# A change to a kernel

A Trainium2 kernel in Tile for eight cores. Each change is traced through the code before it is run; then its result is given, and at the end why.

## The inputs

From the reference program:

~~~python
kernel_name = 'mk_decoder_preln_d1_seqx_r4_80fc40'
~~~

The reference program's inputs, by name, type and shape, before any split over the cores:

~~~text
x: bfloat16 [8, 256, 512]
ctx_512: bfloat16 [8, 256, 128]
L0_attn_Wq: bfloat16 [512, 512]
L0_attn_Wkv: bfloat16 [512, 256]
L0_attn_Wo: bfloat16 [512, 512]
L0_attn_bo: bfloat16 [512]
L0_ffn_gate_w: bfloat16 [32, 512]
L0_ffn_gate_bias: bfloat16 [32]
L0_ffn_w1: bfloat16 [32, 512, 256]
L0_ffn_w2: bfloat16 [32, 256, 512]
L0_ffn_w3: bfloat16 [32, 512, 256]
L0_ffn_shared_gate: bfloat16 [512, 512]
L0_ffn_shared_up: bfloat16 [512, 512]
L0_ffn_shared_down: bfloat16 [512, 512]
~~~

## The kernel

This version passes the check below. Lines that stand in the diff are not repeated here, as marked.

~~~python
import ml_dtypes
import numpy as np
import concourse.bass as bass
from concourse import mybir
F32 = mybir.dt.float32
F16 = mybir.dt.float16
BF = mybir.dt.bfloat16
I32 = mybir.dt.int32
AF = mybir.ActivationFunctionType
ALU = mybir.AluOpType
AX = mybir.AxisListType
ET = mybir.EngineType
ALL8 = [list(range(8))]
MESH = ("core_a", "core_b", "hbm")
EPS = 1e-5
WARM = 40
def input_shard_spec():
    return {
        "x": (MESH, None, None),
        "ctx_512": (MESH, None, None),
        "L0_ffn_w1": (MESH, None, None),
        "L0_ffn_w2": (MESH, None, None),
        "L0_ffn_w3": (MESH, None, None),
    }
def _alibi_table():
    slopes = (2.0 ** -0.5) ** np.arange(1, 17)
    p = np.arange(128)
    keys = [128 + p, np.where(p < 64, 192 + p, p), 64 + p]
    t = np.zeros((128, 2, 2, 2, 2, 3, 64), np.float32)
    for s in range(3):
        q = 64 * (s + 1) + np.arange(64)
        d = np.abs(keys[s][:, None] - q[None, :])
        for h in range(16):
            g, j = h // 4, h % 4
            v = np.where(d > 64, np.exp(-slopes[h] * (d - 65.0)), 0.0)
            t[:, g // 2, j // 2, j % 2, g % 2, s, :] = v
    return t.reshape(128, -1).astype(np.float16)
def _const16():
# ... lines 39 to 46 stand in the diff
    rsel[:64] = (p[:64, None] % 16) == (p[None, :] % 16)
    bdiag = np.zeros((128, 32))
    bdiag[:64] = (p[:64, None] // 16) == (np.arange(32)[None, :] // 8)
    dsel = (p[:, None] // 16) == np.arange(8)[None, :]
    parts = [ident, tri, iota256, tok, iota16, iota8, rsel, bdiag, dsel]
    offs, o = [], 0
    for a in parts:
        offs.append((o, o + a.shape[1]))
        o += a.shape[1]
    return np.concatenate(parts, 1).astype(np.float16), offs
def kernel(tc, ins, outs):
    nc = tc.nc
    out = outs[0]
    c16_np, offs = _const16()
    c16_d = nc.inline_tensor(c16_np, name="c16_tab")
    ali_d = nc.inline_tensor(_alibi_table(), name="alibi_tab")
# ... lines 63 to 70 stand in the diff
        def S(shape, dt, name, pool=sb, **kw):
            return pool.tile(shape, dt, name=name, **kw)
        def P1(dt=F32, shape=None):
            ncnt[0] += 1
            return ps.tile(shape or [128, 512], dt, name=f"s1_{ncnt[0]}", tag="s1", bufs=4)
        def P2(dt=F32, shape=None):
            ncnt[0] += 1
            return ps.tile(shape or [128, 2, 512], dt, name=f"s2_{ncnt[0]}", tag="s2", bufs=2)
        mm = nc.tensor.matmul
        V, A, G = nc.vector, nc.scalar, nc.gpsimd
        x_sb = S([128, 2, 512], BF, "x_sb")
# ... lines 82 to 99 stand in the diff
        nc.sync.dma_start(out=bo[:], in_=ins["L0_attn_bo"][:].unsqueeze(0))
        gw = S([32, 512], BF, "gw")
        nc.sync.dma_start(out=gw[:], in_=ins["L0_ffn_gate_w"][:, :])
        gb16 = S([128, 32], BF, "gb16")
        nc.sync.dma_start(out=gb16[:], in_=ins["L0_ffn_gate_bias"][:].partition_broadcast(128))
        pid = nc.sync.partition_id()
        toff = S([128, 1], F32, "toff")
        nc.sync.dma_start(out=toff[:], in_=off_d[bass.ds(pid, 1), :].squeeze(0).partition_broadcast(128))
        wsg = S([128, 4, 512], BF, "wsg")
        wsu = S([128, 4, 512], BF, "wsu")
        wsd = S([128, 4, 512], BF, "wsd")
        for t, k in ((wsg, "L0_ffn_shared_gate"), (wsu, "L0_ffn_shared_up"), (wsd, "L0_ffn_shared_down")):
            nc.sync.dma_start(out=t[:], in_=ins[k][:, :].rearrange("(k p) n -> p k n", p=128))
        w13 = S([128, 2, 4, 4, 256], BF, "w13", tag="big")
        w1, w3 = w13[:, 0], w13[:, 1]
        w2 = S([128, 4, 2, 512], BF, "w2")
        nc.sync.dma_start(out=w1, in_=ins["L0_ffn_w1"][:, :, :].rearrange("e (k p) f -> p e k f", p=128))
        nc.sync.dma_start(out=w3, in_=ins["L0_ffn_w3"][:, :, :].rearrange("e (k p) f -> p e k f", p=128))
        nc.sync.dma_start(out=w2[:], in_=ins["L0_ffn_w2"][:, :, :].rearrange("e (k p) h -> p e k h", p=128))
        def cc(i):
            return c16[:, offs[i][0]:offs[i][1]]
        id16, tri, iota256, tokid, iota16, iota8, rsel, bdiag, dsel = [cc(i) for i in range(9)]
        idf = cf[:, 0:128]
        cte = cf[:, 128:160]
        one16 = S([128, 128], F16, "one16")
# ... lines 125 to 135 stand in the diff
            mm(wps[:, 0:128], lhsT=one16[:], rhs=one16[:], start=True, stop=True)
        xT = S([128, 4, 256], BF, "xT", tag="t2a")
        tp = P1(BF, [128, 4, 256])
# ... lines 139 to 177 stand in the diff
        cw = S([128, 2], F32, "cw")
# ... lines 179 to 235 stand in the diff
                (2, lo, 1, hi), (2, hi, 0, hi), (3, lo, 0, hi), (3, hi, 1, lo))):
            A.activation(out=va[dp, s, :, 0:32], in_=vps[sp, a, :].rearrange("p (g d) -> p g d", d=32), func=AF.Copy,
                         scale=r1[sp, a:a + 1])
        on = S([128, 2, 512], F16, "on", tag="t2b")
        rec1 = S([128, 2, 16], F32, "rec1")
        pts = {}
        for gp in range(2):
            for jp in range(2):
                t = P2()
                for jj in range(2):
                    j = 2 * jp + jj
                    rr = slice(32 * j, 32 * j + 32)
                    for gl in range(2):
                        g = 2 * gp + gl
                        for s in range(3):
                            c0 = (gl * 3 + s) * 64
                            mm(t[:, jj, c0:c0 + 64], lhsT=kT[rr, g, 64 * s:64 * s + 128], rhs=qT[rr, g, 64 * (s + 1):64 * (s + 2)],
                               start=True, stop=True)
                pe = S([128, 2, 2, 3, 64], F16, f"pe{gp}{jp}")
# ... lines 255 to 423 stand in the diff
        V.reciprocal(out=ws[:], in_=ws[:])
        wg16 = S([128, 2, 32], F16, "wg16")
        V.tensor_tensor(out=wg16[:], in0=wgt[:], in1=ws[:].unsqueeze(2).to_broadcast([128, 2, 32]), op=ALU.mult)
        aw = S([128, 8, 2, 32], F16, "aw")
# ... lines 428 to 433 stand in the diff
                for k in range(4):
                    mm(dst[:, f, :], lhsT=w[:, k, f * 128:(f + 1) * 128], rhs=hT[:, k, :], start=k == 0, stop=k == 3)
        th = S([128, 4, 256], F32, "th", tag="t4f")
        A.activation(out=th[:], in_=sg[:], func=AF.Tanh, scale=0.5)
        V.scalar_tensor_tensor(out=th[:], in0=th[:], scalar=1.0, in1=sg[:], op0=ALU.add, op1=ALU.mult)
        sT = S([128, 4, 256], BF, "sT", tag="t2d")
        V.scalar_tensor_tensor(out=sT[:], in0=th[:], scalar=0.5, in1=su[:], op0=ALU.mult, op1=ALU.mult)
        pidv = nc.vector.partition_id()
        mo = S([128, 16, 4], BF, "mo")
        V.tensor_copy(out=mo[:], in_=am[:].rearrange("p r a e -> p (r a) e")[:, :, bass.ds(pidv * 4, 4)])
        wo_ = S([128, 16, 4], F16, "wo_")
        V.tensor_copy(out=wo_[:], in_=aw[:].rearrange("p r a e -> p (r a) e")[:, :, bass.ds(pidv * 4, 4)])
        pe_ps = P1(F32, [128, 16, 4])
        mm(pe_ps[:], lhsT=tri, rhs=mo[:], start=True, stop=False)
        for c in range(15):
            mm(pe_ps[:, c + 1:16, :], lhsT=one16[:], rhs=mo[:, c:c + 1, :].to_broadcast([128, 15 - c, 4]),
               start=False, stop=c == 14)
        posi = S([128, 16, 4], I32, "posi")
        V.scalar_tensor_tensor(out=posi[:], in0=mo[:], scalar=-1024.0, in1=pe_ps[:], op0=ALU.mult, op1=ALU.add)
        plo, phi = S([128, 16, 4], I32, "plo"), S([128, 16, 4], I32, "phi")
        V.tensor_scalar(out=plo[:], in0=posi[:], scalar1=15, scalar2=None, op0=ALU.bitwise_and)
        V.tensor_scalar(out=phi[:], in0=posi[:], scalar1=4, scalar2=None, op0=ALU.arith_shift_right)
        oa = S([128, 16, 4, 16], F16, "oa", tag="t2e")
        obt = S([128, 16, 4, 8], F16, "obt")
        obv = S([128, 16, 2, 32], F16, "obv")
        V.tensor_tensor(out=oa[:], in0=plo[:].unsqueeze(3).to_broadcast([128, 16, 4, 16]),
                        in1=iota16.unsqueeze(1).unsqueeze(1).to_broadcast([128, 16, 4, 16]), op=ALU.is_equal)
        V.tensor_tensor(out=obt[:], in0=phi[:].unsqueeze(3).to_broadcast([128, 16, 4, 8]),
                        in1=iota8.unsqueeze(1).unsqueeze(1).to_broadcast([128, 16, 4, 8]), op=ALU.is_equal)
        V.tensor_tensor(out=obv[:, :, 0, :], in0=obt[:].rearrange("p c e j -> p c (e j)"),
                        in1=tokid.unsqueeze(2).to_broadcast([128, 16, 32]), op=ALU.mult)
        V.tensor_tensor(out=obv[:, :, 1, :].rearrange("p c (e j) -> p c e j", j=8), in0=obt[:],
                        in1=wo_[:].unsqueeze(3).to_broadcast([128, 16, 4, 8]), op=ALU.mult)
        ip = P1(F32, [128, 64])
        for c in range(16):
            mm(ip[0:64, :], lhsT=oa[:, c].rearrange("p e r -> p (e r)"), rhs=obv[:, c].rearrange("p t j -> p (t j)"),
               start=c == 0, stop=c == 15)
        im = S([64, 2, 32], F16, "im")
        V.tensor_tensor(out=im[:], in0=ip[0:64, :].rearrange("p (t j) -> p t j", t=2),
                        in1=bdiag[0:64, :].unsqueeze(1).to_broadcast([64, 2, 32]), op=ALU.mult)
        ip2 = P1(F32, [128, 8, 8])
        mm(ip2[:], lhsT=rsel[0:64, :], rhs=im[:].rearrange("p t j -> p (t j)"), start=True, stop=True)
        isel = S([128, 8, 8], F32, "isel")
        V.tensor_tensor(out=isel[:], in0=ip2[:], in1=dsel.unsqueeze(1).to_broadcast([128, 8, 8]), op=ALU.mult)
        isum = S([128, 8], F32, "isum")
        V.tensor_reduce(out=isum[:], in_=isel[:], axis=AX.X, op=ALU.add)
        gidx = S([128, 4], I32, "gidx")
# ... lines 481 to 487 stand in the diff
            ci.remote_dma_broadcast_einops(gall[:], isum[:, 0:4], remote_sem=ci.sems[0], repeat="R p e -> S p R e")
# ... lines 489 to 498 stand in the diff
                mm(acc[c][:], lhsT=sT[:, f, c * 128:(c + 1) * 128], rhs=wsd[:, f, :], start=f == 0, stop=False)
        oball = [S([128, 8, 512], BF, f"oball{e}") for e in range(4)]
        obm = [S([128, 512], BF, f"obm{e}") for e in range(4)]
        with tc.collective(replica_groups=ALL8, shared_outs=[t[:] for t in oball], sems=4, stream="o") as c3:
            for e in range(4):
                tp = P1(F16, [128, 4, 128])
                for k in range(4):
                    nc.tensor.transpose(tp[:, k, :], xg[e][:, k * 128:(k + 1) * 128], id16)
                xgT = S([128, 4, 128], F16, "xgT", wk)
                V.tensor_copy(out=xgT[:], in_=tp[:])
                hp = P2(F32, [128, 2, 2, 128])
                for i, w in enumerate((w1, w3)):
                    for f in range(2):
                        for k in range(4):
                            mm(hp[:, i, f, :], lhsT=w[:, e, k, f * 128:(f + 1) * 128], rhs=xgT[:, k, :], start=k == 0, stop=k == 3)
                tt = S([128, 2, 128], F32, "tt", wk)
                A.activation(out=tt[:], in_=hp[:, 0], func=AF.Tanh, scale=0.5)
                V.scalar_tensor_tensor(out=tt[:], in0=tt[:], scalar=1.0, in1=hp[:, 0], op0=ALU.add, op1=ALU.mult)
                hd = S([128, 2, 128], BF, "hd", wk)
                V.scalar_tensor_tensor(out=hd[:], in0=tt[:], scalar=0.5, in1=hp[:, 1], op0=ALU.mult, op1=ALU.mult)
                yp = P2()
                for f in range(2):
# ... lines 521 to 526 stand in the diff
            for c in range(2):
                for r in range(8):
                    mm(acc[c][:], lhsT=ohT[:, e, r, c * 128:(c + 1) * 128], rhs=oball[e][:, r, :], start=False, stop=e == 3 and r == 7)
        fo = S([128, 2, 512], BF, "fo")
        for c in range(2):
            V.tensor_tensor(out=fo[:, c, :], in0=acc[c][:], in1=x2[:, c, :], op=ALU.add)
        fall = S([128, 8, 2, 512], BF, "fall", tag="big")
        with tc.collective(replica_groups=ALL8, shared_outs=[fall[:]], sems=1, stream="f") as c4:
            c4.remote_dma_broadcast_einops(fall[:], fo[:], remote_sem=c4.sems[0], repeat="R p a f -> S p R a f")
            c4.wait_inc(c4.sems[0], 16, acquire=[fall[:]])
        for b in range(8):
            (nc.sync if b % 2 else nc.scalar).dma_start(out=out[b].rearrange("(a p) d -> p a d", p=128), in_=fall[:, b])
~~~

## The check

Each version is built for the chip and then run in the instruction-level simulator with its race detector on. The run must end, and the outputs must be finite and agree with the reference within bounds. A version can fail by a data race, a semaphore race, a deadlock, NaN or inf, wrong values, a read of memory that it has not written, or a refusal by the build. The simulator fills memory that was never written with NaN and refuses most reads of bytes that still belong to an earlier tile. Tile gives a tile its slot at its first write; tiles of one tag take their slots in the order in which the code first writes them, while other ready work may be reordered; a deadlock over slots is found when the kernel is built. The race detector takes semaphore waits and drains, with what follows from them, as order. Queue order serves between TensorE's matmuls and transposes, except in the row-tile case below; on another engine it does not order a compute instruction's write after an earlier compute instruction's read, whatever the distance. It also counts as data races, when nothing orders them, two engines on one PSUM bank and 32-partition quadrant, reads included; two matmuls from different row tiles of one tiling mode into one bank and quadrant; and two Pool instructions in which different Q7 cores both read or both write the same 16 partitions, the cores being counted from each operand's start partition. A wait on an engine's compute instruction covers its earlier compute instructions. Most reads of SBUF or PSUM bytes last written under another tensor's name are refused, padding included.

## Change 1, to the kernel above

~~~diff
--- before.py
+++ after.py
@@ -39,8 +39,9 @@
     p = np.arange(128)
     ident = np.eye(128)
     tri = (p[:, None] < p[None, :]).astype(np.float32)
-    iota256 = np.tile(np.arange(256)[None, :], (128, 1))
-    tok = p[:, None] + 128 * np.arange(16)[None, :] - 2047
+    iota256 = np.tile(np.concatenate([p, 1024 + p])[None, :], (128, 1))
+    c = np.arange(16)[None, :]
+    tok = p[:, None] + 128 * (c // 2) + 1024 * (c % 2) - 2047
     iota16 = np.tile(np.arange(16)[None, :], (128, 1))
     iota8 = np.tile(np.arange(8)[None, :] - 64, (128, 1))
     rsel = np.zeros((128, 128))
@@ -63,8 +64,9 @@
     cf_np = np.concatenate([np.eye(128), np.tile(1e-30 * np.arange(1, 33)[None, :], (128, 1))], 1).astype(np.float32)
     cf_d = nc.inline_tensor(cf_np, name="cf32_tab")
     idb_d = nc.inline_tensor(np.eye(128).astype(ml_dtypes.bfloat16), name="idb_tab")
-    off_d = nc.inline_tensor((2047.0 - 256.0 * np.arange(8)[:, None]).astype(np.float32), name="off_tab")
-    dx = nc.dram_tensor("x3_all", [8, 2, 128, 512], F16)
+    off_d = nc.inline_tensor((2047.0 - 128.0 * np.arange(8)[:, None]).astype(np.float32), name="off_tab")
+    dxa = nc.dram_tensor("x3_all", [2, 8, 128, 512], F16)
+    dx = [dxa[0], dxa[1]]
     with tc.sbuf_pool(name="sb", bufs=1) as sb, tc.sbuf_pool(name="wk", bufs=2) as wk, \
             tc.psum_pool(name="ps", bufs=1) as ps, tc.manual_schedule(engines={ET.PE}):
         ncnt = [0]
@@ -82,18 +84,18 @@
         nc.sync.dma_start(out=x_sb[:], in_=ins["x"][0].rearrange("(a p) d -> p a d", p=128))
         idb = S([128, 128], BF, "idb")
         nc.scalar.dma_start(out=idb[:], in_=idb_d[:])
+        wkv = S([128, 4, 256], BF, "wkv")
+        nc.sync.dma_start(out=wkv[:], in_=ins["L0_attn_Wkv"][:, :].rearrange("(k p) n -> p k n", p=128))
         wq = S([128, 4, 512], BF, "wq", tag="t4a")
         nc.sync.dma_start(out=wq[:], in_=ins["L0_attn_Wq"][:, :].rearrange("(k p) n -> p k n", p=128))
-        wkv = S([128, 4, 256], BF, "wkv")
-        nc.sync.dma_start(out=wkv[:], in_=ins["L0_attn_Wkv"][:, :].rearrange("(k p) n -> p k n", p=128))
+        cf = S([128, 160], F32, "cf")
+        nc.sync.dma_start(out=cf[:], in_=cf_d[:])
+        ali = S([128, 2, 2, 2, 2, 3, 64], F16, "ali")
+        nc.sync.dma_start(out=ali[:].rearrange("p a b c d e f -> p (a b c d e f)"), in_=ali_d[:])
         c16 = S([128, c16_np.shape[1]], F16, "c16")
         nc.sync.dma_start(out=c16[:], in_=c16_d[:])
-        cf = S([128, 160], F32, "cf")
-        nc.sync.dma_start(out=cf[:], in_=cf_d[:])
         ctx = S([128, 2, 128], BF, "ctx")
         nc.sync.dma_start(out=ctx[:], in_=ins["ctx_512"][0].rearrange("(a p) d -> p a d", p=128))
-        ali = S([128, 2, 2, 2, 2, 3, 64], F16, "ali")
-        nc.sync.dma_start(out=ali[:].rearrange("p a b c d e f -> p (a b c d e f)"), in_=ali_d[:])
         wo = S([128, 4, 512], BF, "wo", tag="t4f")
         nc.sync.dma_start(out=wo[:], in_=ins["L0_attn_Wo"][:, :].rearrange("(k p) n -> p k n", p=128))
         bo = S([1, 512], BF, "bo")
@@ -125,11 +127,17 @@
         V.memset(one16[:], 1.0)
         neghalf = S([128, 2], F32, "neghalf")
         V.memset(neghalf[:], -0.5)
-        def rstd_of(mv, name):
-            ve = S([128, 2], F32, name + "_ve")
-            V.tensor_scalar(out=ve[:], in0=mv[:, :, 1], scalar1=EPS, scalar2=None, op0=ALU.add)
-            r = S([128, 2], F32, name + "_r")
-            G.tensor_tensor(out=r[:], in0=ve[:], in1=neghalf[:], op=ALU.pow)
+        bm4 = S([128, 1], F32, "bm4")
+        V.memset(bm4[:], -4.0)
+        va = S([128, 4, 4, 33], F16, "va")
+        G.memset(va[:], 1.0)
+        vc = S([128, 2, 8, 17], BF, "vc")
+        G.memset(vc[:], 1.0)
+        def rstd_of(var, n, name):
+            ve = S([128, n], F32, name + "_ve")
+            V.tensor_scalar(out=ve[:], in0=var, scalar1=EPS, scalar2=None, op0=ALU.add)
+            r = S([128, n], F32, name + "_r")
+            G.tensor_tensor(out=r[:], in0=ve[:], in1=neghalf[:, 0:n], op=ALU.pow)
             return r
         wps = P1()
         for i in range(WARM):
@@ -139,39 +147,61 @@
         for k in range(4):
             for a in range(2):
                 nc.tensor.transpose(tp[:, k, a * 128:(a + 1) * 128], x_sb[:, a, k * 128:(k + 1) * 128], idb[:])
-        V.tensor_copy(out=xT[:, 0:2], in_=tp[:, 0:2])
-        A.copy(out=xT[:, 2:4], in_=tp[:, 2:4])
-        kTr = S([128, 8, 256], BF, "kTr")
-        ctxr = S([128, 2, 8, 8, 16], BF, "ctxr", tag="t4c")
-        for kc in range(2):
-            (V.tensor_copy if kc else A.copy)(
-                out=ctxr[:, kc], in_=ctx[:, kc].rearrange("p (g d) -> p g d", d=16).unsqueeze(2).to_broadcast([128, 8, 8, 16]))
-        for h in range(2):
-            tk = P1(BF, [128, 4, 256])
-            for gg in range(4):
-                g = 4 * h + gg
-                for kc in range(2):
-                    nc.tensor.transpose(
-                        tk[:, gg, kc * 128:(kc + 1) * 128],
-                        ctxr[:, kc, g].rearrange("p r d -> p (r d)"), idb[:])
-            (V.tensor_copy if h else A.copy)(out=kTr[:, 4 * h:4 * h + 4], in_=tk[:])
-        vc = S([128, 2, 8, 17], BF, "vc")
-        V.memset(vc[:], 1.0)
-        V.tensor_copy(out=vc[:, :, :, 0:16], in_=ctx[:].rearrange("p a (g d) -> p a g d", d=16))
+        A.copy(out=xT[:, 0:2], in_=tp[:, 0:2])
+        V.tensor_copy(out=xT[:, 2:4], in_=tp[:, 2:4])
         st1 = S([128, 2, 6], F32, "st1")
         mv1 = S([128, 2, 2], F32, "mv1")
         for a in range(2):
             V.bn_stats(out=st1[:, a, :], in_=x_sb[:, a, :])
         for a in range(2):
             V.bn_aggr(out=mv1[:, a, :], in_=st1[:, a, :])
-        r1 = rstd_of(mv1, "ln1")
+        r1 = rstd_of(mv1[:, :, 1], 2, "ln1")
         nmr = S([128, 2], F32, "nmr")
         V.scalar_tensor_tensor(out=nmr[:], in0=mv1[:, :, 0], scalar=-1.0, in1=r1[:], op0=ALU.mult, op1=ALU.mult)
+        wkr = S([128, 4, 4, 4, 32], BF, "wkr", tag="t4b")
+        V.tensor_copy(out=wkr[:], in_=wkv[:, :, 0:128].rearrange("p k (g d) -> p k g d", d=32).unsqueeze(3).to_broadcast([128, 4, 4, 4, 32]))
         sab = S([128, 2], F32, "sab")
         for a in range(2):
             junk = S([128, 512], BF, "junk", wk)
             A.activation(out=junk[:], in_=x_sb[:, a, :], func=AF.Abs, scale=r1[:, a:a + 1], bias=nmr[:, a:a + 1],
                          accum_out=sab[:, a:a + 1])
+        mps = P1()
+        for k in range(4):
+            mm(mps[0:1, 0:256], lhsT=one16[:, 0:1], rhs=xT[:, k, :], start=k == 0, stop=k == 3)
+        mrow = S([1, 256], F16, "mrow")
+        V.tensor_scalar(out=mrow[:], in0=mps[0:1, 0:256], scalar1=-1.0 / 512, scalar2=None, op0=ALU.mult)
+        cskv = S([1, 256], F16, "cskv")
+        cps = P1()
+        for k in range(4):
+            mm(cps[0:1, 0:256], lhsT=one16[:, 0:1], rhs=wkv[:, k, :], start=k == 0, stop=k == 3)
+        V.tensor_copy(out=cskv[:], in_=cps[0:1, 0:256])
+        ckr = S([1, 4, 4, 32], F16, "ckr")
+        V.tensor_copy(out=ckr[:], in_=cskv[:, 0:128].rearrange("p (g d) -> p g d", d=32).unsqueeze(2).to_broadcast([1, 4, 4, 32]))
+        kps = P2(F32, [128, 4, 256])
+        LV = slice(64, 256)
+        for g in range(4):
+            for k in range(4):
+                mm(kps[:, g, 0:192], lhsT=wkr[:, k, g].rearrange("p r d -> p (r d)"), rhs=xT[:, k, LV], start=k == 0, stop=False)
+            mm(kps[:, g, 0:192], lhsT=ckr[:, g].rearrange("p r d -> p (r d)"), rhs=mrow[:, LV], start=False, stop=True)
+        bcr = P1(F32, [128, 256])
+        for a in range(2):
+            mm(bcr[:, a * 128:(a + 1) * 128], lhsT=r1[:, a:a + 1].to_broadcast([128, 128]), rhs=idf, start=True, stop=True)
+        bc1 = S([128, 1, 256], F32, "bc1")
+        V.tensor_copy(out=bc1[:, 0, :], in_=bcr[:])
+        csq = S([1, 512], F16, "csq")
+        cps = P1()
+        for k in range(4):
+            mm(cps[0:1, :], lhsT=one16[:, 0:1], rhs=wq[:, k, :], start=k == 0, stop=k == 3)
+        A.copy(out=csq[:], in_=cps[0:1, :])
+        kT = S([128, 4, 256], F16, "kT", tag="t2e")
+        for b0, k0 in ((0, 64), (128, 0)):
+            V.tensor_tensor(out=kT[:, :, b0:b0 + 128], in0=kps[:, :, k0:k0 + 128],
+                            in1=bc1[:, :, 64 + k0:192 + k0].to_broadcast([128, 4, 128]), op=ALU.mult)
+        qps = P2(F32, [128, 4, 256])
+        for g in range(4):
+            for k in range(4):
+                mm(qps[:, g, 0:192], lhsT=wq[:, k, g * 128:(g + 1) * 128], rhs=xT[:, k, LV], start=k == 0, stop=False)
+            mm(qps[:, g, 0:192], lhsT=csq[:, g * 128:(g + 1) * 128], rhs=mrow[:, LV], start=False, stop=True)
         esb = S([128, 2], F32, "esb")
         A.activation(out=esb[:], in_=sab[:], func=AF.Exp, scale=-1.0)
         V.tensor_scalar(out=esb[:], in0=esb[:], scalar1=1.0, scalar2=None, op0=ALU.add)
@@ -179,57 +209,20 @@
         V.reciprocal(out=cw[:], in_=esb[:])
         qr = S([128, 2], F32, "qr")
         V.scalar_tensor_tensor(out=qr[:], in0=cw[:], scalar=float(32 ** -0.5), in1=r1[:], op0=ALU.mult, op1=ALU.mult)
-        mps = P1()
-        for k in range(4):
-            mm(mps[0:1, 0:256], lhsT=one16[:, 0:1], rhs=xT[:, k, :], start=k == 0, stop=k == 3)
-        mrow = S([1, 256], F16, "mrow")
-        A.activation(out=mrow[:], in_=mps[0:1, 0:256], func=AF.Copy, scale=-1.0 / 512)
-        csq = S([1, 512], F16, "csq")
-        cps = P1()
-        for k in range(4):
-            mm(cps[0:1, :], lhsT=one16[:, 0:1], rhs=wq[:, k, :], start=k == 0, stop=k == 3)
-        A.copy(out=csq[:], in_=cps[0:1, :])
-        cskv = S([1, 256], F16, "cskv")
-        cps = P1()
-        for k in range(4):
-            mm(cps[0:1, 0:256], lhsT=one16[:, 0:1], rhs=wkv[:, k, :], start=k == 0, stop=k == 3)
-        A.copy(out=cskv[:], in_=cps[0:1, 0:256])
-        qps = P2(F32, [128, 4, 256])
-        for g in range(4):
-            for k in range(4):
-                mm(qps[:, g, :], lhsT=wq[:, k, g * 128:(g + 1) * 128], rhs=xT[:, k, :], start=k == 0, stop=False)
-            mm(qps[:, g, :], lhsT=csq[:, g * 128:(g + 1) * 128], rhs=mrow[:], start=False, stop=True)
-        kps = P2(F32, [128, 4, 256])
-        wkr = S([128, 4, 4, 4, 32], BF, "wkr", tag="t4b")
-        V.tensor_copy(out=wkr[:], in_=wkv[:, :, 0:128].rearrange("p k (g d) -> p k g d", d=32).unsqueeze(3).to_broadcast([128, 4, 4, 4, 32]))
-        ckr = S([1, 4, 4, 32], F16, "ckr")
-        A.copy(out=ckr[:], in_=cskv[:, 0:128].rearrange("p (g d) -> p g d", d=32).unsqueeze(2).to_broadcast([1, 4, 4, 32]))
-        for g in range(4):
-            for k in range(4):
-                mm(kps[:, g, :], lhsT=wkr[:, k, g].rearrange("p r d -> p (r d)"), rhs=xT[:, k, :], start=k == 0, stop=False)
-            mm(kps[:, g, :], lhsT=ckr[:, g].rearrange("p r d -> p (r d)"), rhs=mrow[:], start=False, stop=True)
+        bcq = P1(F32, [128, 256])
+        for a in range(2):
+            mm(bcq[:, a * 128:(a + 1) * 128], lhsT=qr[:, a:a + 1].to_broadcast([128, 128]), rhs=idf, start=True, stop=True)
+        bc2 = S([128, 1, 256], F32, "bc2")
+        A.copy(out=bc2[:, 0, :], in_=bcq[:])
+        qT = S([128, 4, 256], F16, "qT", tag="t2d")
+        for hf in range(2):
+            V.tensor_tensor(out=qT[:, 2 * hf:2 * hf + 2, LV], in0=qps[:, 2 * hf:2 * hf + 2, 0:192],
+                            in1=bc2[:, :, LV].to_broadcast([128, 2, 192]), op=ALU.mult)
         vps = P1(F32, [128, 2, 128])
         for a in range(2):
             for k in range(4):
                 mm(vps[:, a, :], lhsT=xT[:, k, a * 128:(a + 1) * 128], rhs=wkv[:, k, 128:256], start=k == 0, stop=False)
             mm(vps[:, a, :], lhsT=mrow[:, a * 128:(a + 1) * 128], rhs=cskv[:, 128:256], start=False, stop=True)
-        bcp = P1(F32, [128, 2, 256])
-        for i, t in enumerate((qr, r1)):
-            for a in range(2):
-                mm(bcp[:, i, a * 128:(a + 1) * 128], lhsT=t[:, a:a + 1].to_broadcast([128, 128]), rhs=idf,
-                   start=True, stop=True)
-        bc = S([128, 2, 256], F32, "bc")
-        A.copy(out=bc[:], in_=bcp[:])
-        qT = S([128, 4, 256], F16, "qT", tag="t2d")
-        kT = S([128, 4, 256], F16, "kT", tag="t2e")
-        for hf in range(2):
-            V.tensor_tensor(out=qT[:, 2 * hf:2 * hf + 2], in0=qps[:, 2 * hf:2 * hf + 2],
-                            in1=bc[:, 0:1].to_broadcast([128, 2, 256]), op=ALU.mult)
-            for b0, k0 in ((0, 128), (128, 64)):
-                V.tensor_tensor(out=kT[:, 2 * hf:2 * hf + 2, b0:b0 + 128], in0=kps[:, 2 * hf:2 * hf + 2, k0:k0 + 128],
-                                in1=bc[:, 1:2, k0:k0 + 128].to_broadcast([128, 2, 128]), op=ALU.mult)
-        va = S([128, 4, 4, 33], F16, "va")
-        V.memset(va[:], 1.0)
         lo, hi = slice(0, 64), slice(64, 128)
         for i, (s, dp, a, sp) in enumerate((
                 (0, slice(0, 128), 0, slice(0, 128)), (1, slice(0, 128), 1, slice(0, 128)),
@@ -255,169 +248,234 @@
                 A.activation(out=pe[:].rearrange("p a b c d -> p a (b c d)"), in_=t[:, :, 0:384], func=AF.Exp)
                 V.tensor_tensor(out=pe[:], in0=pe[:], in1=ali[:, gp, jp], op=ALU.mult)
                 pts[gp, jp] = pe
-        for gp in range(2):
-            o0 = P1(F32, [128, 8, 33])
-            o1 = P1(F32, [128, 8, 33])
-            for gl in range(2):
-                g = 2 * gp + gl
-                for a in range(2):
-                    mm(o0[0:64, gl * 4:gl * 4 + 4, :], lhsT=one16[:, 0:64],
-                       rhs=va[:, a, g, :].unsqueeze(1).to_broadcast([128, 4, 33]), start=a == 0, stop=a == 1)
-                for j in range(4):
-                    pe = pts[gp, j // 2]
-                    for s, (o, pp) in enumerate(((o0, hi), (o1, lo), (o1, hi))):
-                        mm(o[pp, gl * 4 + j, :], lhsT=pe[:, j % 2, gl, s, :], rhs=va[:, s + 1, g, :], start=True, stop=True)
-            for a, o in enumerate((o0, o1)):
+        kTr = S([128, 8, 256], BF, "kTr")
+        ctxr = S([128, 2, 8, 8, 16], BF, "ctxr", tag="t4c")
+        for kc in range(2):
+            G.tensor_copy(out=ctxr[:, kc], in_=ctx[:, kc].rearrange("p (g d) -> p g d", d=16).unsqueeze(2).to_broadcast([128, 8, 8, 16]))
+        G.tensor_copy(out=vc[:, :, :, 0:16], in_=ctx[:].rearrange("p a (g d) -> p a g d", d=16))
+        def ctx_keys(h):
+            tk = P1(BF, [128, 4, 256])
+            for gg in range(4):
+                g = 4 * h + gg
+                for kc in range(2):
+                    nc.tensor.transpose(tk[:, gg, kc * 128:(kc + 1) * 128], ctxr[:, kc, g].rearrange("p r d -> p (r d)"), idb[:])
+            (V.tensor_copy if h else A.copy)(out=kTr[:, 4 * h:4 * h + 4], in_=tk[:])
+        x1 = S([128, 2, 512], F32, "x1")
+        hl = S([128, 2, 32, 2, 16], F16, "hl", tag="t4d")
+        q2T = S([128, 2, 8, 128], F16, "q2T")
+        oT = S([128, 2, 4, 128], F16, "oT", tag="t2c")
+        qn = S([128, 2, 512], F32, "qn", tag="t4e")
+        def av(a):
+            for gp in range(2):
+                o = P1(F32, [128, 8, 33])
+                for gl in range(2):
+                    g = 2 * gp + gl
+                    if a == 0:
+                        for c in range(2):
+                            mm(o[0:64, gl * 4:gl * 4 + 4, :], lhsT=one16[:, 0:64],
+                               rhs=va[:, c, g, :].unsqueeze(1).to_broadcast([128, 4, 33]), start=c == 0, stop=c == 1)
+                    for j in range(4):
+                        pe = pts[gp, j // 2]
+                        for s, pp in (((0, hi),), ((1, lo), (2, hi)))[a]:
+                            mm(o[pp, gl * 4 + j, :], lhsT=pe[:, j % 2, gl, s, :], rhs=va[:, s + 1, g, :], start=True, stop=True)
                 r = rec1[:, a, gp * 8:gp * 8 + 8]
                 V.reciprocal(out=r, in_=o[:, :, 32])
                 V.tensor_tensor(out=on[:, a, gp * 256:(gp + 1) * 256].rearrange("p (h d) -> p h d", d=32),
                                 in0=o[:, :, 0:32], in1=r.unsqueeze(2).to_broadcast([128, 8, 32]), op=ALU.mult)
-        oT = S([128, 4, 256], F16, "oT", tag="t2c")
-        tp = P1(F16, [128, 4, 256])
-        for k in range(4):
-            for a in range(2):
-                nc.tensor.transpose(tp[:, k, a * 128:(a + 1) * 128], on[:, a, k * 128:(k + 1) * 128], id16)
-        V.tensor_copy(out=oT[:, 0:2], in_=tp[:, 0:2])
-        A.copy(out=oT[:, 2:4], in_=tp[:, 2:4])
-        x1 = S([128, 2, 512], F32, "x1")
-        for a in range(2):
+        def proj(a):
+            tp = P1(F16, [128, 4, 128])
+            for k in range(4):
+                nc.tensor.transpose(tp[:, k, :], on[:, a, k * 128:(k + 1) * 128], id16)
+            V.tensor_copy(out=oT[:, a], in_=tp[:])
             wp = P1()
             for k in range(4):
-                mm(wp[:], lhsT=oT[:, k, a * 128:(a + 1) * 128], rhs=wo[:, k, :], start=k == 0, stop=False)
+                mm(wp[:], lhsT=oT[:, a, k, :], rhs=wo[:, k, :], start=k == 0, stop=False)
             mm(wp[:], lhsT=one16[0:1, :], rhs=bo[:], start=False, stop=True)
             V.tensor_tensor(out=x1[:, a, :], in0=wp[:], in1=x_sb[:, a, :], op=ALU.add)
-        st2 = S([128, 2, 6], F32, "st2")
-        mv2 = S([128, 2, 2], F32, "mv2")
-        for a in range(2):
-            V.bn_stats(out=st2[:, a, :], in_=x1[:, a, :])
-            V.bn_aggr(out=mv2[:, a, :], in_=st2[:, a, :])
-        r2 = rstd_of(mv2, "ln2")
-        qn = S([128, 2, 512], F32, "qn", tag="t4e")
-        hl = S([128, 2, 32, 2, 16], F16, "hl", tag="t4d")
-        for a in range(2):
-            V.tensor_scalar(out=qn[:, a, :], in0=x1[:, a, :], scalar1=mv2[:, a, 0:1], scalar2=r2[:, a:a + 1],
+            st = S([128, 6], F32, f"st2{a}")
+            mv = S([128, 2], F32, f"mv2{a}")
+            V.bn_stats(out=st[:], in_=x1[:, a, :])
+            V.bn_aggr(out=mv[:], in_=st[:])
+            r2 = rstd_of(mv[:, 1:2], 1, f"ln2{a}")
+            V.tensor_scalar(out=qn[:, a, :], in0=x1[:, a, :], scalar1=mv[:, 0:1], scalar2=r2[:, 0:1],
                             op0=ALU.subtract, op1=ALU.mult)
             q3 = qn[:, a, :].rearrange("p (h d) -> p h d", d=16)
-            A.copy(out=hl[:, a, :, 0, :], in_=q3)
+            if a == 0:
+                A.copy(out=hl[:, a, :, 0, :], in_=q3)
+            else:
+                G.tensor_copy(out=hl[:, a, :, 0, :], in_=q3)
             V.tensor_tensor(out=hl[:, a, :, 1, :], in0=q3, in1=hl[:, a, :, 0, :], op=ALU.subtract)
-        q2T = S([128, 8, 256], F16, "q2T")
-        for h in range(2):
-            tq = P1(F16, [128, 4, 256])
-            for gg in range(4):
-                g = 4 * h + gg
-                for a in range(2):
-                    nc.tensor.transpose(tq[:, gg, a * 128:(a + 1) * 128],
-                                        hl[:, a, 4 * g:4 * g + 4].rearrange("p h t d -> p (h t d)"), id16)
-            V.tensor_copy(out=q2T[:, 4 * h:4 * h + 2], in_=tq[:, 0:2])
-            A.copy(out=q2T[:, 4 * h + 2:4 * h + 4], in_=tq[:, 2:4])
+        def q2(a):
+            tq = P1(F16, [128, 8, 128])
+            for g in range(8):
+                nc.tensor.transpose(tq[:, g, :], hl[:, a, 4 * g:4 * g + 4].rearrange("p h t d -> p (h t d)"), id16)
+            if a == 0:
+                V.tensor_copy(out=q2T[:, a, 0:4], in_=tq[:, 0:4])
+                A.copy(out=q2T[:, a, 4:8], in_=tq[:, 4:8])
+            else:
+                V.tensor_copy(out=q2T[:, a], in_=tq[:])
         x2 = S([128, 2, 512], F32, "x2")
         rec2 = S([128, 2, 32], F32, "rec2")
-        st3 = S([128, 2, 8, 6], F32, "st3")
-        units = [(g, jp) for g in range(8) for jp in range(2)]
-        sps, avps = {}, {}
+        st3 = S([128, 2, 4, 6], F32, "st3")
+        mv3 = S([128, 2, 2], F32, "mv3")
+        xh = S([128, 2, 512], F16, "xh", tag="t2a")
+        xl = S([128, 2, 512], F16, "xl", tag="t2c")
+        x2T = S([128, 2, 4, 2, 128], F16, "x2T", tag="t4e")
+        x3h = S([128, 2, 512], F16, "x3h")
+        hT = S([128, 4, 256], F16, "hT", tag="t2b")
+        gwT = S([128, 4, 32], BF, "gwT")
+        csg = S([128, 32], F32, "csg")
+        gbf = S([128, 32], F32, "gbf")
+        scr = S([128, 2, 32], F32, "scr")
+        mk = S([128, 2, 32], BF, "mk")
+        sps, avps, lgs, r3s = {}, {}, {}, {}
+        def gate_consts():
+            tg = P1(BF, [128, 4, 32])
+            for k in range(4):
+                nc.tensor.transpose(tg[:, k, :], gw[:, k * 128:(k + 1) * 128], idb[0:32, 0:32])
+            V.tensor_copy(out=gwT[:], in_=tg[:])
+            tc_ = P1(F32, [128, 32])
+            for k in range(4):
+                mm(tc_[:], lhsT=one16[:], rhs=gwT[:, k, :], start=k == 0, stop=k == 3)
+            V.tensor_copy(out=csg[:], in_=tc_[:])
+            V.tensor_copy(out=gbf[:], in_=gb16[:])
         def scores(u):
-            g, jp = units[u]
+            a, gp, jp = u // 8, (u % 8) // 2, u % 2
             t = P2()
-            for jj in range(2):
-                rr = slice(32 * (2 * jp + jj), 32 * (2 * jp + jj) + 32)
+            for gl in range(2):
                 for kc in range(2):
-                    mm(t[:, jj, kc * 256:(kc + 1) * 256], lhsT=kTr[rr, g, kc * 128:(kc + 1) * 128], rhs=q2T[rr, g, :],
-                       start=True, stop=True)
-            p2 = S([128, 2, 2, 256], F16, "p2", wk, bufs=3)
-            A.activation(out=p2[:].rearrange("p a b c -> p a (b c)"), in_=t[:], func=AF.Exp, scale=0.25, bias=bm4[:])
+                    for jj in range(2):
+                        rr = slice(32 * (2 * jp + jj), 32 * (2 * jp + jj) + 32)
+                        g = 2 * gp + gl
+                        c0 = (gl * 2 + kc) * 128
+                        mm(t[:, jj, c0:c0 + 128], lhsT=kTr[rr, g, kc * 128:(kc + 1) * 128], rhs=q2T[rr, a, g, :],
+                           start=True, stop=True)
+            p2 = S([128, 2, 2, 2, 128], F16, "p2", wk, bufs=3)
+            A.activation(out=p2[:].rearrange("p a g b c -> p a (g b c)"), in_=t[:], func=AF.Exp, scale=0.25, bias=bm4[:])
             sps[u] = p2
-        bm4 = S([128, 1], F32, "bm4")
-        V.memset(bm4[:], -4.0)
+        def avs(u):
+            a, gp, jp = u // 8, (u % 8) // 2, u % 2
+            if jp == 0:
+                avps[a, gp] = P1(F32, [128, 2, 4, 17])
+            t = avps[a, gp]
+            for gl in range(2):
+                for jj in range(2):
+                    for kc in range(2):
+                        mm(t[:, gl, 2 * jp + jj, :], lhsT=sps[u][:, jj, gl, kc, :], rhs=vc[:, kc, 2 * gp + gl, :],
+                           start=kc == 0, stop=kc == 1)
+        def fin(a, gp):
+            t = avps[a, gp]
+            r = rec2[:, a, 8 * gp:8 * gp + 8]
+            V.reciprocal(out=r, in_=t[:, :, :, 16].rearrange("p g h -> p (g h)"))
+            tmp = S([128, 8, 16], F32, "xtmp", wk)
+            V.tensor_tensor(out=tmp[:], in0=t[:, :, :, 0:16].rearrange("p g h d -> p (g h) d"),
+                            in1=r.unsqueeze(2).to_broadcast([128, 8, 16]), op=ALU.mult)
+            sl = slice(gp * 128, gp * 128 + 128)
+            last = a == 1 and gp == 3
+            V.tensor_tensor(out=x2[:, a, sl], in0=tmp[:].rearrange("p h d -> p (h d)"), in1=x1[:, a, sl], op=ALU.add)
+            if last:
+                A.copy(out=xh[:, a, sl], in_=x2[:, a, sl])
+            else:
+                G.tensor_copy(out=xh[:, a, sl], in_=x2[:, a, sl])
+            V.bn_stats(out=st3[:, a, gp, :], in_=x2[:, a, sl])
+            (V if last else G).tensor_tensor(out=xl[:, a, sl], in0=x2[:, a, sl], in1=xh[:, a, sl], op=ALU.subtract)
+        def xtr(a, gp):
+            sl = slice(gp * 128, gp * 128 + 128)
+            tx = P1(F16, [128, 2, 128])
+            nc.tensor.transpose(tx[:, 0, :], xh[:, a, sl], id16)
+            nc.tensor.transpose(tx[:, 1, :], xl[:, a, sl], id16)
+            V.tensor_copy(out=x2T[:, a, gp], in_=tx[:])
+        def logits(a):
+            lg = P1(F32, [128, 32])
+            for gp in range(4):
+                for i in range(2):
+                    mm(lg[:], lhsT=x2T[:, a, gp, i, :], rhs=gwT[:, gp, :], start=gp + i == 0, stop=gp + i == 4)
+            lgs[a] = lg
+        def stats3(a):
+            V.bn_aggr(out=mv3[:, a, :], in_=st3[:, a])
+            r3s[a] = rstd_of(mv3[:, a, 1:2], 1, f"ln3{a}")
+        def norm3(a):
+            if a == 0:
+                V.tensor_scalar(out=x3h[:, a, :], in0=x2[:, a, :], scalar1=mv3[:, a, 0:1], scalar2=r3s[a][:, 0:1],
+                                op0=ALU.subtract, op1=ALU.mult)
+            else:
+                nm = S([128, 1], F32, "nm3")
+                V.scalar_tensor_tensor(out=nm[:], in0=mv3[:, a, 0:1], scalar=-1.0, in1=r3s[a][:], op0=ALU.mult, op1=ALU.mult)
+                A.activation(out=x3h[:, a, :], in_=x2[:, a, :], func=AF.Identity, scale=r3s[a][:, 0:1], bias=nm[:, 0:1])
+            with tc.collective(replica_groups=ALL8, shared_outs=[dx[a][:]], sems=1, stream=f"x{a}") as c1:
+                c1.remote_dma_broadcast_einops(dx[a][:], x3h[:, a, :], remote_sem=c1.sems[0], repeat="R p f -> S R p f")
+                c1.wait_inc(c1.sems[0], 16, acquire=[dx[a][:]])
+        def htr(a):
+            tp = P1(F16, [128, 4, 128])
+            for k in range(4):
+                nc.tensor.transpose(tp[:, k, :], x3h[:, a, k * 128:(k + 1) * 128], id16)
+            V.tensor_copy(out=hT[:, :, a * 128:(a + 1) * 128], in_=tp[:])
+        def gate(a):
+            def T(shape, n):
+                return S(shape, F32, f"{n}{a}")
+            u, sc, scb, g8, gs, gt, gm, sel, tv = (T([128, 32], "gu"), T([128, 32], "gsc"), T([128, 32], "gscb"), T([128, 4, 8], "g8"),
+                                                   T([128, 8], "gs"), T([128, 8], "gt"), T([128, 4], "gm"), T([128, 32], "gsel"), T([128, 8], "gtv"))
+            V.memset(gs[:], -3e38)
+            V.scalar_tensor_tensor(out=u[:], in0=csg[:], scalar=mv3[:, a, 0:1], in1=lgs[a][:], op0=ALU.mult, op1=ALU.subtract)
+            A.activation(out=sc[:], in_=u[:], func=AF.Exp, scale=r3s[a][:, 0:1])
+            V.tensor_scalar(out=sc[:], in0=sc[:], scalar1=1.0, scalar2=None, op0=ALU.add)
+            V.reciprocal(out=scr[:, a, :], in_=sc[:])
+            V.tensor_tensor(out=scb[:], in0=scr[:, a, :], in1=gbf[:], op=ALU.add)
+            for i in range(4):
+                V.max(out=g8[:, i, :], in_=scb[:, i * 8:i * 8 + 8])
+            V.tensor_tensor(out=gs[:, 0:4], in0=g8[:, :, 0], in1=g8[:, :, 1], op=ALU.add)
+            V.max(out=gt[:], in_=gs[:])
+            V.tensor_scalar(out=gm[:], in0=gs[:, 0:4], scalar1=gt[:, 1:2], scalar2=None, op0=ALU.is_ge)
+            V.tensor_tensor(out=sel[:].rearrange("p (g e) -> p g e", e=8), in0=scb[:].rearrange("p (g e) -> p g e", e=8),
+                            in1=gm[:].unsqueeze(2).to_broadcast([128, 4, 8]), op=ALU.mult)
+            V.tensor_tensor(out=sel[:], in0=sel[:], in1=cte, op=ALU.subtract)
+            V.max(out=tv[:], in_=sel[:])
+            V.tensor_scalar(out=mk[:, a, :], in0=sel[:], scalar1=tv[:, 3:4], scalar2=None, op0=ALU.is_ge)
+        av(0)
+        ctx_keys(0)
+        proj(0)
+        av(1)
+        ctx_keys(1)
+        q2(0)
         scores(0)
-        for u, (g, jp) in enumerate(units):
+        scores(1)
+        proj(1)
+        avs(0)
+        scores(2)
+        avs(1)
+        fin(0, 0)
+        q2(1)
+        gate_consts()
+        for u in range(2, 16):
             if u + 1 < 16:
                 scores(u + 1)
-            if jp == 0:
-                avps[g] = P1(F32, [128, 2, 4, 17])
-            t = avps[g]
-            for jj in range(2):
-                for a in range(2):
-                    for kc in range(2):
-                        mm(t[:, a, 2 * jp + jj, :], lhsT=sps[u][:, jj, kc, a * 128:(a + 1) * 128], rhs=vc[:, kc, g, :],
-                           start=kc == 0, stop=kc == 1)
-            if jp == 1:
-                r = rec2[:, :, 4 * g:4 * g + 4]
-                V.reciprocal(out=r, in_=t[:, :, :, 16])
-                tmp = S([128, 2, 4, 16], F32, "xtmp", wk)
-                V.tensor_tensor(out=tmp[:], in0=t[:, :, :, 0:16], in1=r.unsqueeze(3).to_broadcast([128, 2, 4, 16]), op=ALU.mult)
-                sl = slice(g * 64, g * 64 + 64)
-                V.tensor_tensor(out=x2[:, :, sl], in0=tmp[:].rearrange("p a h d -> p a (h d)"), in1=x1[:, :, sl], op=ALU.add)
-                for a in range(2):
-                    V.bn_stats(out=st3[:, a, g, :], in_=x2[:, a, sl])
-        mv3 = S([128, 2, 2], F32, "mv3")
-        for a in range(2):
-            V.bn_aggr(out=mv3[:, a, :], in_=st3[:, a])
-        r3 = rstd_of(mv3, "ln3")
-        x3 = S([128, 2, 512], F32, "x3", tag="t4e")
-        x3h = S([128, 2, 512], F16, "x3h")
-        x3l = S([128, 2, 512], F16, "x3l", tag="t2c")
-        for a in range(2):
-            V.tensor_scalar(out=x3[:, a, :], in0=x2[:, a, :], scalar1=mv3[:, a, 0:1], scalar2=r3[:, a:a + 1],
-                            op0=ALU.subtract, op1=ALU.mult)
-            A.copy(out=x3h[:, a, :], in_=x3[:, a, :])
-            V.tensor_tensor(out=x3l[:, a, :], in0=x3[:, a, :], in1=x3h[:, a, :], op=ALU.subtract)
-        with tc.collective(replica_groups=ALL8, shared_outs=[dx[:]], sems=1, stream="x") as c1:
-            c1.remote_dma_broadcast_einops(dx[:], x3h[:], remote_sem=c1.sems[0], repeat="R p a f -> S R a p f")
-            c1.wait_inc(c1.sems[0], 16, acquire=[dx[:]])
-        gwT = S([128, 4, 32], BF, "gwT")
-        tg = P1(BF, [128, 4, 32])
-        for k in range(4):
-            nc.tensor.transpose(tg[:, k, :], gw[:, k * 128:(k + 1) * 128], idb[0:32, 0:32])
-        V.tensor_copy(out=gwT[:], in_=tg[:])
-        gbf = S([128, 32], F32, "gbf")
-        V.tensor_copy(out=gbf[:], in_=gb16[:])
-        hT, lT = S([128, 4, 256], F16, "hT", tag="t2a"), S([128, 4, 256], F16, "lT", tag="t2b")
-        for src, dst in ((x3h, hT), (x3l, lT)):
-            tp = P1(F16, [128, 4, 256])
-            for k in range(4):
-                for a in range(2):
-                    nc.tensor.transpose(tp[:, k, a * 128:(a + 1) * 128], src[:, a, k * 128:(k + 1) * 128], id16)
-            V.tensor_copy(out=dst[:, 0:2], in_=tp[:, 0:2])
-            A.copy(out=dst[:, 2:4], in_=tp[:, 2:4])
-        lg = P1(F32, [128, 2, 32])
-        for a in range(2):
-            for i, t in enumerate((hT, lT)):
-                for k in range(4):
-                    mm(lg[:, a, :], lhsT=t[:, k, a * 128:(a + 1) * 128], rhs=gwT[:, k, :], start=i + k == 0, stop=i + k == 4)
-        sc = S([128, 2, 32], F32, "sc")
-        A.activation(out=sc[:], in_=lg[:], func=AF.Exp, scale=-1.0)
-        V.tensor_scalar(out=sc[:], in0=sc[:], scalar1=1.0, scalar2=None, op0=ALU.add)
-        scr = S([128, 2, 32], F32, "scr")
-        V.reciprocal(out=scr[:], in_=sc[:])
-        scb = S([128, 2, 32], F32, "scb")
-        V.tensor_tensor(out=scb[:], in0=scr[:], in1=gbf[:].unsqueeze(1).to_broadcast([128, 2, 32]), op=ALU.add)
-        g8 = S([128, 8, 8], F32, "g8")
-        for i in range(8):
-            V.max(out=g8[:, i, :], in_=scb[:, i // 4, (i % 4) * 8:(i % 4) * 8 + 8])
-        gs = S([128, 2, 8], F32, "gs")
-        V.memset(gs[:], -3e38)
-        V.tensor_tensor(out=gs[:, :, 0:4], in0=g8[:, :, 0].rearrange("p (a g) -> p a g", a=2),
-                        in1=g8[:, :, 1].rearrange("p (a g) -> p a g", a=2), op=ALU.add)
-        gt = S([128, 2, 8], F32, "gt")
-        tv = S([128, 2, 8], F32, "tv")
-        gm = S([128, 2, 4], F32, "gm")
-        sel = S([128, 2, 32], F32, "sel")
-        mk = S([128, 2, 32], BF, "mk")
-        wgt = S([128, 2, 32], F32, "wgt")
-        ws = S([128, 2], F32, "ws")
-        for a in range(2):
-            V.max(out=gt[:, a, :], in_=gs[:, a, :])
-        V.tensor_tensor(out=gm[:], in0=gs[:, :, 0:4], in1=gt[:, :, 1:2].to_broadcast([128, 2, 4]), op=ALU.is_ge)
-        V.tensor_tensor(out=sel[:].rearrange("p a (g e) -> p a g e", e=8), in0=scb[:].rearrange("p a (g e) -> p a g e", e=8),
-                        in1=gm[:].unsqueeze(3).to_broadcast([128, 2, 4, 8]), op=ALU.mult)
-        V.tensor_tensor(out=sel[:], in0=sel[:], in1=cte.unsqueeze(1).to_broadcast([128, 2, 32]), op=ALU.subtract)
-        for a in range(2):
-            V.max(out=tv[:, a, :], in_=sel[:, a, :])
-        V.tensor_tensor(out=mk[:], in0=sel[:], in1=tv[:, :, 3:4].to_broadcast([128, 2, 32]), op=ALU.is_ge)
+            avs(u)
+            a, gp = u // 8, (u % 8) // 2
+            if u % 2 == 1:
+                fin(a, gp)
+            elif u > 2 and u != 8:
+                xtr(a, gp - 1)
+            if u == 7:
+                stats3(0)
+            if u == 8:
+                xtr(0, 3)
+                norm3(0)
+            if u == 9:
+                logits(0)
+                gate(0)
+            if u == 11:
+                htr(0)
+        stats3(1)
+        xtr(1, 3)
+        logits(1)
+        gate(1)
         am = S([128, 8, 2, 32], BF, "am")
         with tc.collective(replica_groups=ALL8, shared_outs=[am[:]], sems=1, stream="m") as c2:
             c2.remote_dma_broadcast_einops(am[:], mk[:], remote_sem=c2.sems[0], repeat="R p a e -> S p R a e")
             c2.wait_inc(c2.sems[0], 16, acquire=[am[:]])
+        norm3(1)
+        wgt = S([128, 2, 32], F32, "wgt")
+        ws = S([128, 2], F32, "ws")
         V.tensor_tensor(out=wgt[:], in0=scr[:], in1=mk[:], op=ALU.mult)
         V.tensor_reduce(out=ws[:], in_=wgt[:], axis=AX.X, op=ALU.add)
         V.tensor_scalar(out=ws[:], in0=ws[:], scalar1=1e-20, scalar2=0.5, op0=ALU.add, op1=ALU.mult)
@@ -428,6 +486,7 @@
         with tc.collective(replica_groups=ALL8, shared_outs=[aw[:]], sems=1, stream="w") as cw_:
             cw_.remote_dma_broadcast_einops(aw[:], wg16[:], remote_sem=cw_.sems[0], repeat="R p a e -> S p R a e")
             cw_.wait_inc(cw_.sems[0], 16, acquire=[aw[:]])
+        htr(1)
         sg, su = P2(F32, [128, 4, 256]), P2(F32, [128, 4, 256])
         for dst, w in ((sg, wsg), (su, wsu)):
             for f in range(4):
@@ -481,7 +540,7 @@
         V.tensor_scalar(out=gidx[:], in0=isum[:, 0:4], scalar1=2047.0, scalar2=None, op0=ALU.add)
         xg = [S([128, 512], F16, f"xg{e}") for e in range(4)]
         for e in range(4):
-            G.indirect_dma_start(out=xg[e][:], out_offset=None, in_=dx[:].rearrange("r a p f -> (r a p) f"),
+            G.indirect_dma_start(out=xg[e][:], out_offset=None, in_=dxa[:].rearrange("a r p f -> (a r p) f"),
                                  in_offset=bass.IndirectOffsetOnAxis(ap=gidx[:, e:e + 1], axis=0))
         gall = S([128, 8, 4], F32, "gall")
         with tc.collective(replica_groups=ALL8, shared_outs=[gall[:]], sems=1, stream="i") as ci:
@@ -489,10 +548,6 @@
             ci.wait_inc(ci.sems[0], 16, acquire=[gall[:]])
         gloc = S([128, 8, 4], F32, "gloc")
         V.tensor_scalar(out=gloc[:], in0=gall[:], scalar1=toff[:, 0:1], scalar2=None, op0=ALU.add)
-        ohT = S([128, 4, 8, 256], F16, "ohT")
-        for e in range(4):
-            for r in range(8):
-                V.tensor_scalar(out=ohT[:, e, r, :], in0=iota256, scalar1=gloc[:, r, e:e + 1], scalar2=None, op0=ALU.is_equal)
         acc = [P1(), P1()]
         for c in range(2):
             for f in range(4):
@@ -521,6 +576,10 @@
                     mm(yp[:, 0, :], lhsT=hd[:, f, :], rhs=w2[:, e, f, :], start=f == 0, stop=f == 1)
                 A.activation(out=obm[e][:], in_=yp[:, 0, :], func=AF.Copy, scale=isum[:, 4 + e:5 + e])
                 c3.remote_dma_broadcast_einops(oball[e][:], obm[e][:], remote_sem=c3.sems[e], repeat="R p f -> S p R f")
+            ohT = S([128, 4, 8, 256], F16, "ohT")
+            for e in range(4):
+                for r in range(8):
+                    V.tensor_scalar(out=ohT[:, e, r, :], in0=iota256, scalar1=gloc[:, r, e:e + 1], scalar2=None, op0=ALU.is_equal)
             for e in range(4):
                 c3.wait_inc(c3.sems[e], 16, acquire=[oball[e][:]])
         for e in range(4):
~~~

### Trace

1. Hunks in order.
   - `iota256`, `tok`, `off_d` and `dx` move to a half-major token order: rows are 1024*a + 128*r + p.
   - The loads of wkv, cf, ali and c16 change places.
   - `bm4`, `va` and `vc` are filled early, `va` and `vc` on Pool; `rstd_of` takes a width.
   - Layer 1 is reordered: kps and qps hold 192 columns, bc splits into bc1 and bc2.
   - Attention, projection and cross attention become per-half functions. New users of shared tags are xh (t2a), xl (t2c), x2T (t4e) and hT (t2b).
   - Gate logits come from `x2T` and `csg` instead of hT/lT, and the x collective runs once per half.
   - `norm3(1)` and `htr(1)` follow the mask; the gather reads `dxa`; `ohT` moves after the expert loop.

2. Does the token numbering agree with itself? The mask tile is `am [128, 8, 2, 32]`, flattened `(r a)`, so c = 2r + a. For c = 5 (r = 2, a = 1), `tok` gives p + 256 + 1024 - 2047. The dxa row `(a r p)` is 1024 + 256 + p, which is the same number after `gidx` adds 2047. `off_d` subtracts 128 per core, so core 2 sees p or 1024 + p, and `iota256` is `[p, 1024 + p]`. The values agree.

3. Are the key columns still right? `kps[:, g, 0:192]` holds keys 64 to 255. `(0, 64)` reads kps 64:192, keys 128 to 255, with bc1 128:256. `(128, 0)` reads kps 0:128, keys 64 to 191, with bc1 64:192. The former code put keys 128.. at 0 and 64.. at 128, so the layout is kept. `qT` is written only over `LV` = 64:256, and its reads are `64 * (s + 1):64 * (s + 2)` for s = 0, 1, 2, which is 64:256. Columns 0:64 are not read there.

4. PSUM groups in kps: g = 0 and 1 share a bank, and g = 1 opens with start=True. By the Trainium skill's PSUM page that clears bits, not data, and g = 0 is already closed. In `avs` each two-matmul group closes before the next opens. In `logits` the chain starts at gp + i = 0 and stops only at gp = 3, i = 1, since that is the only sum of 4. These groups hold.

5. Row tiles in `scores`: jj = 0 and jj = 1 use different 32-row strips, and `t[:, jj]` is 512 fp32, exactly one bank each. c0 takes 0, 128, 256, 384. Different row tiles therefore never write one bank within a unit, and the next tile in that slot follows the ACT Exp read. No collision appears.

6. Can slots deadlock? s2 has two slots; each `scores` tile is freed by its Exp. p2 has three: at the start units 0 and 1 are live, avs(0) reads unit 0, scores(2) takes the third, and avs(1) frees another. In the loop only u and u + 1 are live. s1 has four: at u = 8 avps[1, 0] is held until u = 9 while tx comes and goes; at u = 9 lg is added and `gate(0)` frees it. No cycle shows.

7. Shared tags. xh takes xT's slot after vps; xl takes oT's slot, and its first write in `fin(0, 0)` comes after `proj(1)` has finished its matmuls on oT, a wait that Tile generates. No earlier accessor depends on a later one.

8. Operand rules. The Pool instructions (`G.tensor_copy` of ctxr, vc, hl, xh; `G.tensor_tensor` of xl) name SBUF tiles only. The scalars `gt[:, 1:2]`, `tv[:, 3:4]` and `r3s[a][:, 0:1]` are [128, 1]. `csg` is copied from `tc_`, so `u` has only lgs from PSUM. The gate algebra also holds: u = mean*csg - logits, times rstd, is minus the normalized logit, as Exp needs.

9. Does every piece of `x2T` get written before `logits` reads it? The only writer is `xtr`: `V.tensor_copy(out=x2T[:, a, gp], in_=tx[:])`. Before the loop the calls are av, ctx_keys, proj, q2, scores, avs, `fin(0, 0)`, `q2(1)` and `gate_consts()`; none is xtr. The loop runs `range(2, 16)`, and its branch is `elif u > 2 and u != 8: xtr(a, gp - 1)`.
   - u = 2: a = 0, gp = 1. It is even, so the fin branch is skipped, and `u > 2` is false. The call that would have been xtr(0, 0) does not happen.
   - u = 3: fin(0, 1). u = 4: gp = 2, xtr(0, 1). u = 6: gp = 3, xtr(0, 2).
   - u = 8: the elif is skipped, then `xtr(0, 3)` is called explicitly.
   - u = 10, 12, 14: xtr(1, 0), xtr(1, 1), xtr(1, 2). After the loop: xtr(1, 3).

10. Could another printed line fill the missing piece? xtr(0, 0) has no call anywhere in the contiguous hunk, which defines x2T and all its users. No memset of x2T stands there. So `x2T[:, 0, 0]`, 2*128 fp16 or 512 bytes per partition, stays unwritten under that name.

11. Who reads it? At u = 9 `logits(0)` runs gp = 0 first: `lhsT=x2T[:, a, gp, i, :]` with a = 0, gp = 0, i = 0 and then 1. Those bytes lie in the t4e slot, where qn, 2*512 fp32 or 4096 bytes, stood before; x2T is also 2*4*2*128*2 = 4096 bytes. The first 512 bytes were last written as `qn[:, 0, 0:128]`. The read is of bytes belonging to an earlier tile. Even were it allowed, a quarter of the contraction of half 0 would be wrong, but the refusal comes sooner.

12. Remaining places. `htr(0)` at u = 11 follows `norm3(0)` at u = 8, and `htr(1)` follows `norm3(1)`; both halves of hT and x3h are written. The gather reads `dxa` after both halves have been acquired, with each dx[a] in its own collective and semaphore. `mk[:, 0]` and `mk[:, 1]` are both written before the mask broadcast. `ohT` is complete before the final matmuls. Whether the builder accepts the DRAM slice `dxa[0]` as a shared output is not shown by the printed lines.

13. Weighing. The missing xtr(0, 0) is certain on every schedule: no order of instructions can write those 512 bytes. It is met at the first matmul of `logits(0)`, before the mask or routing is used. No certain build fault or earlier race was found. The forecast is that the simulator refuses the read of `x2T[:, 0, 0]`, which still holds qn's data.

Verdict before the run: it reads memory that it has not written, or goes out of bounds (chance of passing: 3 in 100).

### Result

The version read memory that it had not written, or went out of bounds.

~~~text
concourse.bass_interp.WorkerFailure: Worker process crashed during simulation: 1 (exit code 1), 2 (exit code 1), 3 (exit code 1), 4 (exit code 1), 5 (exit code 1), 6 (exit code 1), 7 (exit code 1), 8 (exit code 1)
Worker 1 raised RuntimeError: Attempt to read data for sbuf tensor x2T_413 (id: 69) accessed memory that's potentially conflicting with
- qn_406 (line 74, id: 62)
(The other workers' errors are in this exception's `raised`, and on stderr.)
~~~

## Trying a fix

Steps 9 to 11 found this fault. The refused tensor `x2T_413` (id 69) is `x2T`; its unwritten piece `x2T[:, 0, 0]` still belongs to `qn_406` (id 62), which shares tag t4e. The repair supplies `xtr(0, 0)` at u = 2, where `u > 2` suppressed it.

~~~diff
--- before.py
+++ after.py
@@ -454,5 +454,5 @@
             if u % 2 == 1:
                 fin(a, gp)
-            elif u > 2 and u != 8:
+            elif u != 8:
                 xtr(a, gp - 1)
             if u == 7:
~~~

At u = 2 the branch now calls `xtr(0, 0)`, after `fin(0, 0)` has filled its xh and xl slices; all eight pieces of `x2T` precede their logits. The last readers of `qn` stand earlier, in `proj(1)`. The extra s1 tile coexists with `avps[0, 1]`, within four slots, and is freed by its copy. What remains is a later fault that the crash hid, such as in the split collectives or the values of the gate. Chance of passing: 87 in 100.

The patched version passed the check.

The run confirms that calling `xtr(0, 0)` at u = 2 completes `x2T` and that no later fault appears in this check; the patched version was not run on a chip. The patch cures the fault. It adds only the missing transposes and their copy, gives up no part of the change, and no other printed place needs mending. The hunks of the change passed together; none was tested alone.

## Why change 1 failed

The rule that decides the case is in the stated check: most reads of bytes that still belong to an earlier tile are refused, and the matmul's read of `x2T` in `logits(0)` is one of them. A shared tag hands over the bytes, not a filled tile. Before the change, the loop over `x3h` and `x3l` copied `dst[:, 0:2]` and `dst[:, 2:4]`, so `hT` and `lT` were whole before the logits, with no guard to skip a piece.

A chip would be harmed too (not run): the code leads `logits(0)` to take fp32 bits of `qn`, read as fp16, for 128 of the 512 contracted features of half 0, corrupting its routing logits.

The trace in hindsight. Step 9 decided it by running the loop at u = 2, 3, 4, 6, 8 and on; step 11 followed the unwritten piece to its earlier owner. Their recounts hold: 2*128 fp16 are 512 bytes, and both tiles take 4096 bytes per partition. Step 12 left open whether the builder accepts `dxa[0]` as a shared output; the failing version reached simulation and the patched version leaves those lines unchanged, so the build takes them.

To carry over. When a step that fills a tile piece by piece is staggered behind its producer in a software pipeline, list the pieces that the guards actually write, first trip included, against those that the consumer reads, above all when the tile reuses a tag.
